# Cross-attention block with routed latent experts and a squared-ReLU feed-forward network

A Trainium2 kernel in raw Bass, and a series of changes to it. Each change is traced through the code, then its result is given.

The kernel normalises 896 rows, projects queries, keys and values, runs attention for 32 blocks of one key-value head and one batch, and then applies the output projection, a second normalisation, gated experts, a feed-forward network and a final normalisation. Each float32 operand of these matrix products is split into a high and a low float32r part: the scalar engine copies the high part, and the DVE or Pool subtracts to get the low part. The tensor engine then sums three products per tile in `three`. The sync engine streams slabs and passes queries, keys and values through DRAM, while SBUF regions such as `RB`, `FB` and `YR` are reused from phase to phase. Order between engines, and between two DVE or Pool instructions that share bytes, comes from counted semaphores, with `s_mm` for finished matmul groups and `s_ev` for drained ones.

## The inputs

The reference program's inputs, by name, type and shape:

~~~text
x: float32 [8, 112, 1024]
ctx_4096: float32 [8, 375, 1024]
L0_xattn_Wq: float32 [1024, 4096]
L0_xattn_Wk: float32 [1024, 512]
L0_xattn_Wv: float32 [1024, 512]
L0_xattn_Wo: float32 [4096, 1024]
L0_ffn_gate_w: float32 [1024, 8]
L0_ffn_up_w: float32 [1024, 2048]
L0_ffn_down_w: float32 [2048, 1024]
L0_ffn_fc1_w: float32 [1024, 512]
L0_ffn_fc2_w: float32 [512, 1024]
L0_ffn_expert_w: float32 [512, 512]
L0_ffn_ln_gamma: float32 [1024]
L0_ffn_ln_beta: float32 [1024]
~~~

## The kernel

This version passes the check below. Parts that the changes do not touch are left out, as marked.

~~~python
from contextlib import ExitStack
import concourse.bass as bass
from concourse import mybir
F32 = mybir.dt.float32
F32R = mybir.dt.float32r
ALU = mybir.AluOpType
ACT = mybir.ActivationFunctionType
AX = mybir.AxisListType
P = 128
B, SQ, HID = 8, 112, 1024
SC = 375
NH, NKV, D = 32, 4, 128
G = NH // NKV
INT, LAT, NE = 2048, 512, 8
KEYS = SC + SQ
KP = 488
KT = KP // 4
ROWS = B * SQ
RT = ROWS // P
HALF = ROWS // 2
NK = HID // P
QC = G * SQ
QT = QC // P
QA = 4 * P
SLAB = NK * P
SCALE = float(D) ** -0.5
EPS = 1e-5
T_Q = 0
T_WO = T_Q + NH
T_FC1 = T_WO + NKV * NK
T_EXP = T_FC1 + LAT // P
T_FC2 = T_EXP + LAT // P // 2
T_FFN = T_FC2 + HID // P // 2
N_SLABS = T_FFN + 4 * NK
C_LN1 = 0
C_Q = C_LN1 + 2 * RT
C_KV = C_Q + 2 * NH
C_WO = C_KV + 8 * B
C_LN2 = C_WO + NKV * 2 * NK
C_FC1 = C_LN2 + 4 * RT
C_GATE = C_FC1 + 2 * (LAT // P)
C_EXP = C_GATE + 5
C_FC2 = C_EXP + 2 * (LAT // P)
C_FFN = C_FC2 + 2 * NK
C_LN3 = C_FFN + 8 * NK
C_END = C_LN3 + 2 * RT
H_LN1 = 0
H_Q = H_LN1 + 2 * RT
H_KV = H_Q + 2 * NH
H_LN2 = H_KV + 8 * B
H_FC1 = H_LN2 + 2 * RT
H_EXP = H_FC1 + 2 * (LAT // P)
H_FFN = H_EXP + 2 * (LAT // P)
L_EXP = 0
L_FFN = L_EXP + 2 * (LAT // P)
LN2_GROUPS = [(what, r - (what == "n"), h) for r in range(RT + 1) for what in "yn" for h in range(2)
              if 0 <= r - (what == "n") < RT]
def xattn_ffn(nc, x, ctxT, slabs, wkv, gate, gamma, beta, out):
    with ExitStack() as top:
        def sb(name, cols, dt=F32):
            return top.enter_context(nc.sbuf_tensor(name, [P, cols], dt))
        def sem(name):
            return top.enter_context(nc.semaphore(name))
        def sems(name, n):
            return [sem(f"{name}{j}") for j in range(n)]
        def dram(name, shape):
            return nc.dram_tensor(name, shape, F32).ap()
# ... lines 68 to 75 left out
        RA = sb("act_region", 2 * 2 * NK * KP, F32R)
        RB = sb("mid_region", 16384, F32R)
        RC = sb("slab_split", 4 * SLAB, F32R)
        RD = sb("small_region", 2048, F32R)
        RAW = sb("slab_raw", 2 * SLAB)
        FB = sb("tile_region", 4096)
        YR = sb("y_region", NK * ROWS)
# ... lines 83 to 86 left out
        def part(t, at, n):
            return t[:, at:at + n]
        XT = [part(RA, l * NK * ROWS, NK * ROWS).rearrange("p (k n) -> p k n", k=NK) for l in range(2)]
        AT = [part(RA, l * NK * ROWS, NK * ROWS).rearrange("p (b g s) -> p b g s", b=B, g=G) for l in range(2)]
        ATf = [part(RA, l * NK * ROWS, NK * ROWS).rearrange("p (b c) -> p b c", b=B) for l in range(2)]
        HT = [[part(RA, (2 * j + l) * NK * KP, NK * KP).rearrange("p (k n) -> p k n", k=NK)
               for l in range(2)] for j in range(2)]
        PIECE = 2 * 512
        WKV = [[part(RB, (2 * j + l) * PIECE, PIECE) for l in range(2)] for j in range(8)]
        QST = [[part(RB, 12 * PIECE + (2 * s + l) * ROWS, ROWS) for l in range(2)] for s in range(2)]
        PT = [part(RB, l * 4 * QC, 4 * QC).rearrange("p (t n) -> p t n", t=4) for l in range(2)]
        at = 8 * QC
        QB = [part(RB, at + s * 2 * QC, 2 * QC) for s in range(2)]
        at += 4 * QC
        KB = [part(RB, at + s * 2 * KP, 2 * KP) for s in range(2)]
        at += 4 * KP
        VB = [part(RB, at + s * 8 * D, 8 * D) for s in range(2)]
        IN = [part(RB, l * NK * ROWS, NK * ROWS).rearrange("p (k n) -> p k n", k=NK) for l in range(2)]
        WS = [[part(RC, (2 * s + l) * SLAB, SLAB) for l in range(2)] for s in range(2)]
        KVST = [[part(RD, (2 * s + l) * 512, 512) for l in range(2)] for s in range(2)]
        GT = [part(RD, l * NK * P, NK * P).rearrange("p (k n) -> p k n", k=NK) for l in range(2)]
        RAWS = [part(RAW, s * SLAB, SLAB) for s in range(2)]
        PRAW = [part(FB, s * PIECE, PIECE) for s in range(3)] * 2 + [part(YR, s * PIECE, PIECE) for s in range(2)]
        CRAW = part(FB, 0, NK * SC).rearrange("p (k n) -> p k n", k=NK)
        PR = [part(FB, i * KP, KP) for i in range(QT)]
        XIN = [part(FB, s * HID, HID) for s in range(2)]
        XN = part(FB, 2 * HID, HID)
        BETA = part(FB, 3 * HID, HID)
        RWREP = part(FB, 0, QC).rearrange("p (r n) -> p r n", r=RT)
        LGT = part(FB, ROWS, ROWS)
        RWB = part(FB, 2048, ROWS)
        RELU = part(FB, 3008, HALF)
        SQT = part(FB, 3456, HALF)
        GAMMA = part(FB, 0, HID)
        XB = [part(FB, (1 + s) * HID, HID) for s in range(2)]
        CEN = part(FB, 3 * HID, HID)
        X7 = YR[:, :].rearrange("p (r n) -> p r n", r=RT)
        Y = YR[:, :].rearrange("p (k n) -> p k n", k=NK)
# ... lines 125 to 134 left out
        bank = [top.enter_context(nc.psum_tensor(f"bank{j}", [P, 512], F32)) for j in range(8)]
        GB = [bank[7], bank[3], bank[4], bank[5]]
        SB, TB, AV = bank[0:3], bank[3:5], bank[5:7]
        def gb(c):
            return GB[c % 4]
        s_x = sems("x_loaded", RT)
        s_raw = sems("slab_loaded", 2)
        s_piece = sems("kv_piece_loaded", 5)
        s_ctx = sem("ctx_loaded")
        s_lat = sems("latents_loaded", 2)
        s_xt = sem("xt_stored")
        s_qst = sems("q_stored", 2)
        s_kvst = sems("kv_stored", 2)
        s_qk = sems("qk_loaded", 2)
# ... lines 149 to 191 left out
        def f32(ap):
            return ap.bitcast(F32)
        @block.sync
        def _(sp):
            def slab_raw(t, s, n):
                sp.wait_ge(s_wlo, n + 1)
                sp.dma_start(RAWS[s], slabs[t]).then_inc(s_raw[s], 16)
            for r in range(RT):
                sp.dma_start(X7[:, r, :], x[r * P:(r + 1) * P, :]).then_inc(s_x[r], 16)
                if r == 1:
                    for s in range(2):
                        sp.dma_start(RAWS[s], slabs[s]).then_inc(s_raw[s], 16)
            for j in range(6):
                if j >= 3:
                    sp.wait_ge(s_plo, j - 2)
                sp.dma_start(PRAW[j], wkv[j]).then_inc(s_piece[j % 3], 16)
            sp.wait_ge(s_ev, C_Q)
            for l in range(2):
                for b in range(B):
                    sp.dma_start(xt_d[b, :, l], f32(XT[l][:, :, b * SQ:(b + 1) * SQ])).then_inc(s_xt, 16)
            for j in range(6, 8):
                sp.dma_start(PRAW[j], wkv[j]).then_inc(s_piece[j - 3], 16)
            sp.wait_ge(s_plo, 6)
            sp.dma_start(CRAW, ctxT[0]).then_inc(s_ctx, 16)
            with sp.Fori(0, NKV) as kv:
                for g in range(G):
                    m, s = kv * G + g, g % 2
                    slab_raw(T_Q + m + 2, s, T_Q + m)
                    sp.wait_ge(s_ev, C_Q + 2 * m + 2)
                    for l in range(2):
                        sp.dma_start(q_d[bass.ds(kv * B, B), :, l, g, :].rearrange("b p s -> p b s"),
                                     f32(QST[s][l]).rearrange("p (b s) -> p b s", b=B)).then_inc(s_qst[s], 16)
            def latents(b, j):
                for l in range(2):
                    sp.dma_start(f32(HT[j][l][:, :, SC:KEYS]), xt_d[b, :, l]).then_inc(s_lat[j], 16)
            def kv_batch(b, j, more):
                if more:
                    sp.wait_ge(s_mm, C_KV + 8 * b)
                    latents(b + 1, 1 - j)
                    sp.wait_ge(s_clo, b + 1)
                    sp.dma_start(CRAW, ctxT[b + 1]).then_inc(s_ctx, 16)
                for u in range(8):
                    s = u % 2
                    sp.wait_ge(s_ev, C_KV + 8 * b + u + 1)
                    if u < 4:
                        dst, src = k_d[u, b], part(RD, s * 1024, 1024)
                        sp.dma_start(dst.rearrange("p (l c) -> p l c", l=2),
                                     f32(src).rearrange("p (l c) -> p l c", l=2)[:, :, 0:KP]).then_inc(s_kvst[s], 16)
                    else:
                        for l in range(2):
                            sp.dma_start(v_d[:, b, :, l, u - 4, :].rearrange("h p d -> p h d"),
                                         f32(KVST[s][l])[0:KT, :].rearrange("p (h d) -> p h d", h=NKV)
                                         ).then_inc(s_kvst[s], 16)
            sp.wait_ge(s_mm, C_KV)
            sp.wait_ge(s_xt, 16 * 2 * B)
            latents(0, 0)
# ... lines 248 to 252 left out
            def load_qk(n, s):
                sp.dma_start(f32(QB[s]), q_f[n]).then_inc(s_qk[s], 16)
                sp.dma_start(f32(KB[s]), k_f[n]).then_inc(s_qk[s], 16)
            def load_v(n, s):
                sp.dma_start(f32(VB[s])[0:KT, :], v_f[n]).then_inc(s_v[s], 16)
            sp.wait_ge(s_mm, C_WO)
            for s in range(2):
                sp.wait_ge(s_qst[s], 16 * 2 * NH // 2)
                sp.wait_ge(s_kvst[s], 16 * B * (2 + 4))
            for n in range(2):
                load_qk(n, n)
                load_v(n, n)
            def attention_loads(n, s):
                sp.wait_ge(s_s, QT * n)
                load_qk(n + 1, 1 - s)
                sp.wait_ge(s_av, 2 * n)
                load_v(n + 1, 1 - s)
            def wo_loads(kv):
                with sp.Fori(0, NK // 2) as i:
                    for s in range(2):
                        t = T_WO + kv * NK + 2 * i + s
                        slab_raw(t + 2, s, t)
# ... lines 275 to 279 left out
            with sp.Fori(0, B // 2 - 1) as i:
                for j in range(2):
                    attention_loads((NKV - 1) * B + 2 * i + j + 1, 1 - j)
            sp.wait_ge(s_t, QT * NKV * B)
            sp.dma_start(BETA, beta.partition_broadcast(P)).then_inc(s_misc, 16)
            sp.dma_start(gate_raw[:, :], gate).then_inc(s_misc, 16)
# ... lines 286 to 294 left out
            with sp.Fori(0, (N_SLABS - T_FC1) // 2 - 1) as i:
                for s in range(2):
                    t = T_FC1 + 2 * i + s
                    slab_raw(t + 2, s, t)
            sp.wait_ge(s_lo, L_FFN + 4 * NK)
            for s in range(2):
                sp.wait_ge(s_x2st[s], 16 * ((RT + 1 - s) // 2))
# ... lines 302 to 315 left out
        def _(pool):
            pool.memset(ident[:, :], 0.0).then_inc(s_const, 1)
            pool.memset(ones[:, :], 1.0).then_inc(s_const, 1)
            pool.wait_ge(s_const, 2)
            pool.affine_select(out=ident[:, :], in_=ident[:, :], compare_op=ALU.not_equal, fill=1.0, base=0,
                               pattern=[[-1, P]], channel_multiplier=1).then_inc(s_const, 1)
            def slab_lo(t, s):
                pool.wait_ge(s_whi, t + 1)
                pool.tensor_tensor(WS[s][1], RAWS[s], f32(WS[s][0]), ALU.subtract).then_inc(s_wlo, 1)
            def slabs_lo(t0, n):
                with pool.Fori(0, n // 2) as i:
                    for j in range(2):
                        slab_lo(t0 + 2 * i + j, 1 - j)
            def ctx_lo(b, j):
                pool.wait_ge(s_chi, b + 1)
                pool.tensor_tensor(HT[j][1][:, :, 0:SC], CRAW, f32(HT[j][0][:, :, 0:SC]),
                                   ALU.subtract).then_inc(s_clo, 1)
            slab_lo(0, 0)
            slabs_lo(1, NH)
            pool.wait_ge(s_mm, C_KV)
            pool.wait_ge(s_xt, 16 * 2 * B)
            for j in range(2):
                for l in range(2):
                    pool.memset(f32(HT[j][l][:, :, KEYS:KP]), 0.0).then_inc(s_pad, 1)
            with pool.Fori(0, B // 2) as i:
                for j in range(2):
                    ctx_lo(2 * i + j, j)
            pool.wait_ge(s_plo, 8)
            pool.memset(YR[:, :], 0.0).then_inc(s_zero, 1)
            pool.wait_ge(s_clo, B)
            pool.memset(FB[:, 0:QT * KP].rearrange("p (i c) -> p i c", i=QT)[:, :, KEYS:KP], 0.0).then_inc(s_zero, 1)
            for s in range(2):
                pool.wait_ge(s_kvst[s], 16 * B * (2 + 4))
            pool.memset(f32(RD[:, :]), 0.0).then_inc(s_gz, 1)
            def p_normalise(n):
                for i in range(QT):
                    pool.wait_ge(s_rec, QT * n + i + 1)
                    pool.tensor_tensor(PR[i], PR[i], rrow[:, i:i + 1].broadcast_to([P, KP]),
                                       ALU.mult).then_inc(s_pn, 1)
# ... lines 355 to 361 left out
            slabs_lo(T_WO + 1 + (NKV - 1) * NK, NK)
            pool.wait_ge(s_misc, 32)
            for r in range(RT):
                pool.wait_ge(s_xn, RT + r + 1)
                pool.tensor_tensor(XIN[r % 2], XIN[r % 2], BETA, ALU.add).then_inc(s_x2b, 1)
            slabs_lo(T_FC1 + 1, N_SLABS - T_FC1 - 2)
            slab_lo(N_SLABS - 1, 1)
        @block.scalar
        def _(act):
            def slab_hi(t, s, c):
                act.wait_ge(s_raw[s], 16 * (t // 2 + 1) if isinstance(t, int) else t[1])
                act.wait_ge(s_mm, c)
                act.activation(WS[s][0], RAWS[s], ACT.Copy).then_inc(s_whi, 1)
            def loads(t0, i):
                return (None, 16 * (t0 // 2 + 1) + 16 * i)
            def hi(c, dst, src, scale=1.0):
                act.wait_ge(s_mm, c + 1)
                act.activation(dst, src, ACT.Copy, scale=scale).then_inc(s_hi, 1)
            def sqrt_var(r, n):
                act.wait_ge(s_agg, n + 1)
                act.activation(sd[:, r:r + 1], mv[:, r, 1:2], ACT.Sqrt, bias=eps_ap).then_inc(s_sd, 1)
            def xt_hi(r, h, c):
                hi(c, XT[0][:, 4 * h:4 * h + 4, r * P:(r + 1) * P],
                   gb(c)[:, :].rearrange("p (k n) -> p k n", k=4))
# ... lines 386 to 394 left out
            for j in range(6):
                act.wait_ge(s_piece[j % 3], 16 * (j // 3 + 1))
                act.activation(WKV[j][0], PRAW[j], ACT.Copy).then_inc(s_phi, 1)
            with act.Fori(0, NH // 2) as i:
                for s in range(2):
                    m = 2 * i + s
                    slab_hi(loads(T_Q + 2 * s, i), 1 - s, C_Q + 2 * m)
                    act.wait_ge(s_qst[s], 32 * i)
                    for h in range(2):
                        c = C_Q + 2 * s + h
                        hi(C_Q + 2 * m + h, QST[s][0][:, h * HALF:(h + 1) * HALF], gb(c)[:, 0:HALF], SCALE)
            for s in range(2):
                act.wait_ge(s_qst[s], 16 * 2 * NH // 2)
            for j in range(6, 8):
                act.wait_ge(s_piece[j - 3], 16)
                act.activation(WKV[j][0], PRAW[j], ACT.Copy).then_inc(s_phi, 1)
            def ctx_hi(b, j, c):
                act.wait_ge(s_ctx, 16 * (b + 1))
                act.wait_ge(s_mm, c)
                act.activation(HT[j][0][:, :, 0:SC], CRAW, ACT.Copy).then_inc(s_chi, 1)
            def kv_hi(b, j, before, more):
                if more:
                    ctx_hi(b + 1, 1 - j, C_KV + 8 * b)
                for u in range(8):
                    s, c = u % 2, C_KV + u
                    p, n = (P, KP) if u < 4 else (KT, 512)
                    act.wait_ge(s_kvst[s], before + [0, 0, 16, 16, 32, 32, 64, 64][u])
                    hi(C_KV + 8 * b + u, KVST[s][0][0:p, 0:n], gb(c)[0:p, 0:n])
            act.wait_ge(s_xt, 16 * 2 * B)
            ctx_hi(0, 0, C_KV)
            with act.Fori(0, B // 2 - 1) as i:
                for j in range(2):
                    kv_hi(2 * i + j, j, (2 * i + j) * 96, True)
            kv_hi(B - 2, 0, (B - 2) * 96, True)
            kv_hi(B - 1, 1, (B - 1) * 96, False)
            def exp(n, i):
                act.wait_ge(s_max, QT * n + i + 1)
                act.activation(PR[i][:, 0:KEYS], SB[i % 3][:, 0:KEYS], ACT.Exp, bias=negmax[:, i:i + 1],
                               accum_out=rowsum[:, i:i + 1]).then_inc(s_exp, 1)
            def attention(n, b, scores, av):
                for i in range(QT):
                    if av:
                        act.wait_ge(s_t, QT * (n - 1) + i + 1)
                        act.activation(PT[0][0:KT, :, i * P:(i + 1) * P],
                                       TB[i % 2][0:KT, :].rearrange("p (t n) -> p t n", t=4),
                                       ACT.Copy).then_inc(s_pth, 1)
                    if scores and i >= 1:
                        exp(n, i - 1)
                if scores:
                    exp(n, QT - 1)
                if av:
                    for a, (lo, up) in enumerate(((0, QA), (QA, QC))):
                        act.wait_ge(s_av, 2 * (n - 1) + a + 1)
                        act.activation(ATf[0][:, b, lo:up], AV[a][:, 0:up - lo], ACT.Copy).then_inc(s_avh, 1)
            def wo_slabs(kv):
                with act.Fori(0, NK // 2) as i:
                    for s in range(2):
                        slab_hi((None, 16 * (T_WO // 2 + 1 + s) + 16 * (kv * (NK // 2) + i)), 1 - s,
                                C_WO + kv * 2 * NK + 4 * i + 2 * s)
# ... lines 454 to 468 left out
            def to_inner(c, j, h, dst):
                hi(c, dst[:, j, h * HALF:(h + 1) * HALF], gb(c)[:, 0:HALF])
# ... lines 471 to 514 left out
        def _(dve):
            chain = [0]
            def link(ins):
                chain[0] += 1
                ins.then_inc(s_link, 1)
                dve.wait_ge(s_link, chain[0])
            def lo(c, h, dst, src, hi_of):
                dve.wait_ge(s_hi, h + 1)
                dve.tensor_tensor(dst, src, f32(hi_of), ALU.subtract).then_inc(s_ev, 1)
            def xt_lo(r, h, c, nh):
                at = (slice(None), slice(4 * h, 4 * h + 4), slice(r * P, (r + 1) * P))
                lo(c, nh, XT[1][at], gb(c)[:, :].rearrange("p (k n) -> p k n", k=4), XT[0][at])
            def mean_var(r, n, halves):
                for h in range(2):
                    ins = dve.bn_stats(stats[:, 6 * h:6 * h + 6], halves[h])
                link(ins)
                dve.bn_aggr(mv[:, r, :], stats).then_inc(s_agg, 1)
                dve.wait_ge(s_agg, n + 1)
            def reciprocal_sd(r, n):
                dve.wait_ge(s_sd, n + 1)
                link(dve.reciprocal(rs[:, r:r + 1], sd[:, r:r + 1]))
            def normalise(r, n, dst, src):
                reciprocal_sd(r, n)
                dve.tensor_scalar(dst, src, mv[:, r, 0:1], rs[:, r:r + 1], ALU.subtract, ALU.mult).then_inc(s_xn, 1)
            link(dve.memset(small[:, 208:209], EPS))
            for r in range(RT + 2):
                if r < RT:
                    dve.wait_ge(s_x[r], 16)
                    mean_var(r, r, [X7[:, r, 0:512], X7[:, r, 512:1024]])
                if 1 <= r <= RT:
                    normalise(r - 1, r - 1, X7[:, r - 1, :], X7[:, r - 1, :])
                if r >= 2:
                    for h in range(2):
                        c = C_LN1 + 2 * (r - 2) + h
                        xt_lo(r - 2, h, c, H_LN1 + 2 * (r - 2) + h)
            def piece_lo(j):
                dve.wait_ge(s_phi, j + 1)
                dve.tensor_tensor(WKV[j][1], PRAW[j], f32(WKV[j][0]), ALU.subtract).then_inc(s_plo, 1)
            for j in range(6):
                piece_lo(j)
            with dve.Fori(0, NH // 2) as i:
                for s in range(2):
                    for h in range(2):
                        dve.wait_ge(s_hi, H_Q + 4 * i + 2 * s + h + 1)
                        cols = slice(h * HALF, (h + 1) * HALF)
                        dve.scalar_tensor_tensor(out=QST[s][1][:, cols], in0=gb(C_Q + 2 * s + h)[:, 0:HALF],
                                                 scalar=SCALE, in1=f32(QST[s][0][:, cols]),
                                                 op0=ALU.mult, op1=ALU.subtract).then_inc(s_ev, 1)
            for j in range(6, 8):
                piece_lo(j)
# ... lines 565 to 569 left out
            def reciprocal_sum(n, i):
                dve.wait_ge(s_exp, QT * n + i + 1)
                dve.reciprocal(rrow[:, i:i + 1], rowsum[:, i:i + 1]).then_inc(s_rec, 1)
            def attention(n, b, scores, av):
                for i in range(QT):
                    if av:
                        dve.wait_ge(s_pth, QT * (n - 1) + i + 1)
                        cols = slice(i * P, (i + 1) * P)
                        dve.tensor_tensor(PT[1][0:KT, :, cols], TB[i % 2][0:KT, :].rearrange("p (t n) -> p t n", t=4),
                                          f32(PT[0][0:KT, :, cols]), ALU.subtract).then_inc(s_ptl, 1)
                    if scores:
                        dve.wait_ge(s_s, QT * n + i + 1)
                        dve.reduce_max(negmax[:, i:i + 1], SB[i % 3][:, 0:KEYS], AX.X,
                                       negate=True).then_inc(s_max, 1)
                        if i >= 2:
                            reciprocal_sum(n, i - 2)
                if scores:
                    for i in range(QT - 2, QT):
                        reciprocal_sum(n, i)
                if av:
                    for a, (first, end) in enumerate(((0, QA), (QA, QC))):
                        dve.wait_ge(s_avh, 2 * (n - 1) + a + 1)
                        dve.tensor_tensor(ATf[1][:, b, first:end], AV[a][:, 0:end - first],
                                          f32(ATf[0][:, b, first:end]), ALU.subtract).then_inc(s_avl, 1)
            def add_to_y(c, c_static, m, h):
                dve.wait_ge(s_mm, c + 1)
                cols = slice(h * HALF, (h + 1) * HALF)
                dve.tensor_tensor(Y[:, m, cols], Y[:, m, cols], gb(c_static)[:, 0:HALF], ALU.add).then_inc(s_ev, 1)
            def y_slabs(c0, c_static):
                with dve.Fori(0, NK // 2) as i:
                    for s in range(2):
                        for h in range(2):
                            add_to_y(c0 + 4 * i + 2 * s + h, c_static + 2 * s + h, 2 * i + s, h)
# ... lines 603 to 613 left out
            for g, (what, r, h) in enumerate(LN2_GROUPS):
                c, cols = C_LN2 + g, slice(512 * h, 512 * h + 512)
                if what == "y":
                    dve.wait_ge(s_mm, c + 1)
                    if h == 0:
                        dve.wait_ge(s_xin[r % 2], 16 * (r // 2 + 1))
                    dve.tensor_tensor(XIN[r % 2][:, cols], XIN[r % 2][:, cols], gb(c)[:, :], ALU.add).then_inc(s_ev, 1)
                    if h == 1:
                        dve.wait_ge(s_ev, c + 1)
                        mean_var(r, RT + r, [XIN[r % 2][:, 0:512], XIN[r % 2][:, 512:1024]])
                        if r >= 1:
                            dve.wait_ge(s_mm, C_LN2 + 4 * r + 2)
                        normalise(r, RT + r, XN, XIN[r % 2])
                else:
                    xt_lo(r, h, c, nh)
                    nh += 1
            dve.wait_ge(s_phi, 9)
            dve.tensor_tensor(GT[1][:, :, 0:NE], gate_raw[:, :].rearrange("p (k e) -> p k e", k=NK),
                              f32(GT[0][:, :, 0:NE]), ALU.subtract).then_inc(s_gs, 1)
            def inner_lo(c, nh, m, h):
                cols = slice(h * HALF, (h + 1) * HALF)
                lo(c, nh, IN[1][:, m, cols], gb(c)[:, 0:HALF], IN[0][:, m, cols])
# ... lines 636 to 640 left out
            for h in range(2):
                c = C_GATE + h
                dve.wait_ge(s_mm, c + 1)
                dve.tensor_copy(LGT[0:NE, h * HALF:(h + 1) * HALF], gb(c)[0:NE, 0:HALF]).then_inc(s_ev, 1)
            c = C_GATE + 2
            dve.wait_ge(s_mm, c + 1)
            dve.tensor_copy(lg, gb(c)[:, 0:RT * NE]).then_inc(s_ev, 1)
            dve.wait_ge(s_ev, c + 1)
            for r in range(RT):
                ins = dve.max(top8[:, r * NE:(r + 1) * NE], lg[:, r * NE:(r + 1) * NE])
# ... lines 651 to 653 left out
            for r in range(RT):
                dve.tensor_scalar(RWREP[:, r, :], ones[:, :], rw[:, r:r + 1], None, ALU.mult).then_inc(s_rw, 1)
            for a, (first, end) in enumerate(((0, QA), (QA, QC))):
                dve.wait_ge(s_mm, C_GATE + 4 + a)
                dve.tensor_copy(RWB[:, first:end], gb(C_GATE + 3 + a)[:, 0:end - first]).then_inc(s_ev, 1)
            dve.wait_ge(s_ev, C_EXP)
            for m in range(LAT // P):
                for h in range(2):
                    c, cols = C_EXP + 2 * m + h, slice(h * HALF, (h + 1) * HALF)
                    dve.wait_ge(s_mm, c + 1)
                    dve.wait_ge(s_lo, L_EXP + 2 * m + h)
                    dve.tensor_tensor(SQT, gb(c)[:, 0:HALF], RWB[:, cols], ALU.mult).then_inc(s_ev, 1)
                    dve.wait_ge(s_hi, H_EXP + 2 * m + h + 1)
                    dve.tensor_tensor(IN[1][:, 4 + m, cols], SQT, f32(IN[0][:, 4 + m, cols]),
                                      ALU.subtract).then_inc(s_lo, 1)
            for m in range(NK):
                for h in range(2):
                    c = C_FC2 + 2 * m + h
                    dve.wait_ge(s_mm, c + 1)
                    dve.tensor_copy(Y[:, m, h * HALF:(h + 1) * HALF], gb(c)[:, 0:HALF]).then_inc(s_ev, 1)
            with dve.Fori(0, 2) as f:
                with dve.Fori(0, NK // 2) as i:
                    for s in range(2):
                        for h in range(2):
                            n = f * 2 * NK + 4 * i + 2 * s + h
                            cols = slice(h * HALF, (h + 1) * HALF)
                            dve.wait_ge(s_lo, L_FFN + n)
                            dve.wait_ge(s_relu, n + 1)
                            dve.scalar_tensor_tensor(out=SQT, in0=gb(C_FFN + 2 * s + h)[:, 0:HALF], scalar=0.0,
                                                     in1=RELU, op0=ALU.max, op1=ALU.mult).then_inc(s_ev, 1)
                            dve.wait_ge(s_hi, H_FFN + n + 1)
                            dve.tensor_tensor(IN[1][:, 2 * i + s, cols], SQT, f32(IN[0][:, 2 * i + s, cols]),
                                              ALU.subtract).then_inc(s_lo, 1)
                y_slabs(C_FFN + 2 * NK + f * 4 * NK, C_FFN)
            dve.wait_ge(s_gamma, 16)
            for r in range(RT):
                s, c = r % 2, C_LN3 + 2 * r
                dve.wait_ge(s_mm, c + 2)
                mean_var(r, 2 * RT + r, [gb(c)[:, :], gb(c + 1)[:, :]])
                reciprocal_sd(r, 2 * RT + r)
                for h in range(2):
                    cols = slice(512 * h, 512 * h + 512)
                    ins = dve.scalar_tensor_tensor(out=CEN[:, cols], in0=gb(c + h)[:, :], scalar=mv[:, r, 0:1],
                                                   in1=GAMMA[:, cols], op0=ALU.subtract, op1=ALU.mult)
                    ins.then_inc(s_ev, 1)
                dve.wait_ge(s_ev, c + 2)
                dve.wait_ge(s_xin[s], 16 * ((RT + 1 - s) // 2 + r // 2 + 1))
                dve.scalar_tensor_tensor(out=XB[s], in0=CEN, scalar=rs[:, r:r + 1], in1=XB[s],
                                         op0=ALU.mult, op1=ALU.add).then_inc(s_o, 1)
        @block.tensor
        def _(pe):
            def bank_free(c):
                pe.wait_ge(s_ev, c - 3)
            def three(out_ap, w, a, first, last):
                pe.matmul(out_ap, w[0], a[0], start=first, stop=False)
                pe.matmul(out_ap, w[0], a[1], start=False, stop=False)
                return pe.matmul(out_ap, w[1], a[0], start=False, stop=last)
            def slab_tile(s, act_hl, cols, k0, nk, w0, c, c_static):
                bank_free(c)
                for k in range(nk):
                    w = [WS[s][l][:, (w0 + k) * P:(w0 + k + 1) * P] for l in range(2)]
                    last = three(cols(gb(c_static)), w, [act_hl(l, k0 + k) for l in range(2)], k == 0, k == nk - 1)
                last.then_inc(s_mm, 1)
            def half_of(tiles, h):
                return lambda l, k: tiles[l][:, k, h * HALF:(h + 1) * HALF]
            def whole(b_):
                return b_[:, 0:HALF]
            def transposes(c, src):
                if c >= 4:
                    bank_free(c)
                for k in range(4):
                    last = pe.transpose(gb(c)[:, k * P:(k + 1) * P], src(k), ident[:, :])
                last.then_inc(s_mm, 1)
# ... lines 727 to 740 left out
            def wkv(which, k, l, first, n):
                return WKV[which * 4 + k // 2][l][:, (k % 2) * 512 + first:(k % 2) * 512 + first + n]
            with pe.Fori(0, B // 2) as i:
                for j in range(2):
# ... lines 745 to 747 left out
                    for u in range(8):
                        bank_free(C_KV + 8 * b + u)
                        dst = gb(C_KV + u)
                        for k in range(NK):
# ... lines 752 to 754 left out
                            else:
                                last = three(dst[0:KT, :], [HT[j][l][:, k, (u - 4) * KT:(u - 3) * KT] for l in range(2)],
                                             [wkv(1, k, l, 0, 512) for l in range(2)], k == 0, k == NK - 1)
                        last.then_inc(s_mm, 1)
            def av(s, a, ts):
                first, end = ((0, QA), (QA, QC))[a]
                for t in ts:
                    last = three(AV[a][:, 0:end - first],
                                 [VB[s][0:KT, (l * 4 + t) * D:(l * 4 + t + 1) * D] for l in range(2)],
                                 [PT[l][0:KT, t, first:end] for l in range(2)], t == 0, t == 3)
                return last
            def attention(n, s, loads, scores, with_av):
                for i in range(QT):
                    if with_av:
                        pe.wait_ge(s_pn, QT * (n - 1) + i + 1)
                        pe.wait_ge(s_ptl, QT * (n - 1) + max(i - 1, 0))
                        for t in range(4):
                            last = pe.transpose(TB[i % 2][0:KT, t * P:(t + 1) * P], PR[i][:, t * KT:(t + 1) * KT],
                                                ident[:, :])
                        last.then_inc(s_t, 1)
                    if scores:
                        if i == 0:
                            pe.wait_ge(s_qk[s], loads)
                        if i >= 3 or with_av:
                            pe.wait_ge(s_exp, QT * n + max(i - 2, 0))
                        three(SB[i % 3][:, 0:KP], [QB[s][:, l * QC + i * P:l * QC + (i + 1) * P] for l in range(2)],
                              [KB[s][:, l * KP:(l + 1) * KP] for l in range(2)], True, True).then_inc(s_s, 1)
                    if with_av:
                        if i == 4:
                            pe.wait_ge(s_v[1 - s], loads_of_v(n, s))
                            pe.wait_ge(s_ptl, QT * (n - 1) + 4)
                            pe.wait_ge(s_avl, 2 * (n - 1))
                            av(1 - s, 0, [0])
                        if i == 5:
                            av(1 - s, 0, [1, 2])
                        if i == 6:
                            av(1 - s, 0, [3]).then_inc(s_av, 1)
                            pe.wait_ge(s_ptl, QT * n)
                            av(1 - s, 1, range(4)).then_inc(s_av, 1)
            def loads_of_v(n, s):
                return 8 * (n + 1) if s == 1 else 8 * n
            def loads_of_qk(n, s):
                return 16 * (n + 1) if s == 1 else 16 * (n + 2)
            def wo_slabs(kv):
                with pe.Fori(0, NK // 2) as i:
                    pe.wait_ge(s_avl, 2 * B * (kv + 1))
                    for s in range(2):
                        m = 2 * i + s
                        pe.wait_ge(s_wlo, T_WO + kv * NK + m + 1)
                        for h in range(2):
                            slab_tile(s, lambda l, k: AT[l][:, 4 * h:4 * h + 4, k, :],
                                      lambda b_: b_[:, 0:HALF].rearrange("p (b s) -> p b s", b=4),
                                      0, G, 0, C_WO + kv * 2 * NK + 2 * m + h, C_WO + 2 * s + h)
            pe.wait_ge(s_ev, C_WO)
            attention(0, 0, 32, True, False)
            with pe.Fori(0, NKV - 1) as kv:
                with pe.Fori(0, B // 2) as i:
                    pe.wait_ge(s_ev, C_WO + kv * 2 * NK)
                    for j in range(2):
                        n = kv * B + 2 * i + j + 1
                        attention(n, 1 - j, loads_of_qk(n, 1 - j), True, True)
                wo_slabs(kv)
            pe.wait_ge(s_ev, C_WO + (NKV - 1) * 2 * NK)
            with pe.Fori(0, B // 2 - 1) as i:
                for j in range(2):
                    n = (NKV - 1) * B + 2 * i + j + 1
                    attention(n, 1 - j, loads_of_qk(n, 1 - j), True, True)
            n = NKV * B - 1
            attention(n, 1, loads_of_qk(n, 1), True, True)
            attention(n + 1, 0, 0, False, True)
            wo_slabs(NKV - 1)
            pe.wait_ge(s_ev, C_LN2)
            for g, (what, r, h) in enumerate(LN2_GROUPS):
                if what == "y":
                    transposes(C_LN2 + g, lambda k: Y[:, 4 * h + k, r * P:(r + 1) * P])
                else:
                    pe.wait_ge(s_xn, RT + r + 1)
                    transposes(C_LN2 + g, lambda k: XN[:, (4 * h + k) * P:(4 * h + k + 1) * P])
            pe.wait_ge(s_ev, C_FC1)
            for m in range(LAT // P):
                pe.wait_ge(s_wlo, T_FC1 + m + 1)
# ... lines 836 to 839 left out
            for h in range(2):
                c = C_GATE + h
                bank_free(c)
                for k in range(NK):
                    last = three(gb(c)[:, 0:HALF], [GT[l][:, k, :] for l in range(2)],
                                 [XT[l][:, k, h * HALF:(h + 1) * HALF] for l in range(2)], k == 0, k == NK - 1)
                last.then_inc(s_mm, 1)
            c = C_GATE + 2
            pe.wait_ge(s_ev, C_GATE + 2)
# ... lines 849 to 852 left out
            for a, tiles in enumerate((range(0, 4), range(4, RT))):
                c = C_GATE + 3 + a
                bank_free(c)
                for r in tiles:
                    last = pe.transpose(gb(c)[:, (r % 4) * P:(r % 4 + 1) * P], RWREP[:, r, :], ident[:, :])
                last.then_inc(s_mm, 1)
            for m in range(LAT // P):
                t = T_EXP + m // 2
                pe.wait_ge(s_wlo, t + 1)
                for h in range(2):
                    c = C_EXP + 2 * m + h
                    slab_tile(t % 2, half_of(IN, h), whole, 0, 4, 4 * (m % 2), c, c)
            pe.wait_ge(s_lo, L_FFN)
            for m in range(NK):
                t = T_FC2 + m // 2
                pe.wait_ge(s_wlo, t + 1)
                for h in range(2):
                    c = C_FC2 + 2 * m + h
                    slab_tile(t % 2, half_of(IN, h), whole, 4, 4, 4 * (m % 2), c, c)
            with pe.Fori(0, 2) as f:
                for n, tiles in enumerate((XT, IN)):
                    with pe.Fori(0, NK // 2) as i:
                        if n == 1:
                            pe.wait_ge(s_lo, L_FFN + 2 * NK * (f + 1))
                        for s in range(2):
                            m = 2 * i + s
                            pe.wait_ge(s_wlo, T_FFN + (2 * f + n) * NK + m + 1)
                            for h in range(2):
                                slab_tile(s, half_of(tiles, h), whole, 0, NK, 0,
                                          C_FFN + (2 * f + n) * 2 * NK + 2 * m + h, C_FFN + 2 * s + h)
            pe.wait_ge(s_ev, C_LN3)
            for r in range(RT):
                for h in range(2):
                    transposes(C_LN3 + 2 * r + h, lambda k: Y[:, 4 * h + k, r * P:(r + 1) * P])
def kernel(x, ctx_4096, L0_xattn_Wq, L0_xattn_Wk, L0_xattn_Wv, L0_xattn_Wo, L0_ffn_gate_w, L0_ffn_up_w,
# ... lines 888 to 892 left out
    def tiles(w, nk, per):
        w = np.asarray(w)
        k, m = w.shape
        a = w.reshape(k // (nk * P), nk, P, m // (per * P), per, P)
        return a.transpose(0, 3, 2, 4, 1, 5).reshape(-1, P, per * nk * P)
# ... lines 898 to 911 left out
    for name, a in laid.items():
        a = np.ascontiguousarray(a)
        arrays[f"in_{name}"] = a
        args.append(nc.dram_tensor(f"in_{name}", a.shape, mb.dt.from_np(a.dtype), kind="ExternalInput").ap())
    args.append(nc.dram_tensor("out", (ROWS, HID), mb.dt.float32, kind="ExternalOutput").ap())
# ... lines 917 to 920 left out
~~~

## The check

Each version is built for the chip and then run in the instruction-level simulator with its race detector on. The run must end, and the outputs must be finite and agree with the reference within bounds. A version can fail by a data race (a PSUM bank conflict among them), a semaphore race, a deadlock, NaN or inf, wrong values, a read of memory that it has not written, or a refusal by the build. The simulator fills memory that was never written with NaN and refuses most reads of bytes that still belong to an earlier tile.

## Change 1, to the kernel above

~~~diff
--- before.py
+++ after.py
@@ -657,11 +657,11 @@
                 dve.wait_ge(s_mm, C_GATE + 4 + a)
                 dve.tensor_copy(RWB[:, first:end], gb(C_GATE + 3 + a)[:, 0:end - first]).then_inc(s_ev, 1)
             dve.wait_ge(s_ev, C_EXP)
+            n_lo = L_EXP
             for m in range(LAT // P):
                 for h in range(2):
                     c, cols = C_EXP + 2 * m + h, slice(h * HALF, (h + 1) * HALF)
                     dve.wait_ge(s_mm, c + 1)
-                    dve.wait_ge(s_lo, L_EXP + 2 * m + h)
                     dve.tensor_tensor(SQT, gb(c)[:, 0:HALF], RWB[:, cols], ALU.mult).then_inc(s_ev, 1)
                     dve.wait_ge(s_hi, H_EXP + 2 * m + h + 1)
                     dve.tensor_tensor(IN[1][:, 4 + m, cols], SQT, f32(IN[0][:, 4 + m, cols]),
~~~

The change removes the DVE's wait on `s_lo` before each write of `SQT` in the expert loop and adds a variable `n_lo` that nothing shown reads. Two things are to be checked: whether each multiply into `SQT` follows the DVE's own earlier subtract that reads `SQT`, and whether the wait on `s_hi` places the scalar engine's read of `SQT` before the next overwrite.

`LAT // P` is 4, so the loop makes eight passes over the single buffer `SQT`. Each pass multiplies into it, raising `s_ev`, and then subtracts from it, raising `s_lo`. After the subtract of `m = 0, h = 0`, the pass `m = 0, h = 1` awaits only `dve.wait_ge(s_mm, c + 1)`, which is 249, and multiplies into `SQT` again.

The tensor engine reaches 249 through `pe.wait_ge(s_wlo, t + 1)` and `bank_free(c)`, which asks `s_ev` for 245. Its operands are rows 0 to 3 of `IN`, while the subtract writes row 4. No count on that path contains `s_lo`, and no printed line reads `n_lo`, so no semaphore places the subtract's read before the overwrite.

The `s_hi` wait asks for 165 in the first pass and stands before the subtract, so the scalar engine's increment precedes the next multiply and that place holds. On a chip the DVE's queue is strict FIFO, so the multiply starts behind the subtract. The detector still requires a semaphore, so the second multiply into `SQT` is a data race.

Verdict: it fails with a data race.

Result: the version failed with a data race.

~~~text
RaceCondition: Single-core race (core 0)
WRITE(tile_region) without proper synchronization with prior op READ(tile_region) which is DVE instruction #1080, but this WRITE is only synchronized with DVE instructions through #1079.
Prior Instruction I-2778 : DVE TensorTensor wait:S[hi_of_group]>=165 out=[dt.float32r@mid_region_set+10752:[[16384, 128], [1, 448]]] in=[dt.float32@tile_region_set+3456:[[4096, 128], [1, 448]], dt.float32@mid_region_set+3584:[[16384, 128], [1, 448]]] op=AluOpType.subtract  update:S[lo_of_tile]++1
Current Instruction I-2780 : DVE TensorTensor wait:S[group_done]>=249 out=[dt.float32@tile_region_set+3456:[[4096, 128], [1, 448]]] in=[dt.float32@bank7_set:[[512, 128], [1, 448]], dt.float32@tile_region_set+2496:[[4096, 128], [1, 448]]] op=AluOpType.mult  update:S[group_taken]++1
~~~

## Change 2, to the kernel above

~~~diff
--- before.py
+++ after.py
@@ -24,6 +24,7 @@
 QA = 4 * P
 SLAB = NK * P
 SCALE = float(D) ** -0.5
+FREE = 16
 EPS = 1e-5
 T_Q = 0
 T_WO = T_Q + NH
@@ -257,8 +258,8 @@
                 sp.dma_start(f32(VB[s])[0:KT, :], v_f[n]).then_inc(s_v[s], 16)
             sp.wait_ge(s_mm, C_WO)
             for s in range(2):
-                sp.wait_ge(s_qst[s], 16 * 2 * NH // 2)
-                sp.wait_ge(s_kvst[s], 16 * B * (2 + 4))
+                sp.wait_ge(s_qst[s], FREE + 16 * 2 * NH // 2)
+                sp.wait_ge(s_kvst[s], FREE + 16 * B * (2 + 4))
             for n in range(2):
                 load_qk(n, n)
                 load_v(n, n)
@@ -319,6 +320,8 @@
             pool.wait_ge(s_const, 2)
             pool.affine_select(out=ident[:, :], in_=ident[:, :], compare_op=ALU.not_equal, fill=1.0, base=0,
                                pattern=[[-1, P]], channel_multiplier=1).then_inc(s_const, 1)
+            for n, (free, count) in enumerate([*((q, FREE) for q in (*s_qst, *s_kvst)), (s_avl, 1)]):
+                pool.memset(small[:, 212 + n:213 + n], 0.0).then_inc(free, count)
             def slab_lo(t, s):
                 pool.wait_ge(s_whi, t + 1)
                 pool.tensor_tensor(WS[s][1], RAWS[s], f32(WS[s][0]), ALU.subtract).then_inc(s_wlo, 1)
@@ -345,7 +348,7 @@
             pool.wait_ge(s_clo, B)
             pool.memset(FB[:, 0:QT * KP].rearrange("p (i c) -> p i c", i=QT)[:, :, KEYS:KP], 0.0).then_inc(s_zero, 1)
             for s in range(2):
-                pool.wait_ge(s_kvst[s], 16 * B * (2 + 4))
+                pool.wait_ge(s_kvst[s], FREE + 16 * B * (2 + 4))
             pool.memset(f32(RD[:, :]), 0.0).then_inc(s_gz, 1)
             def p_normalise(n):
                 for i in range(QT):
@@ -404,7 +407,7 @@
                         c = C_Q + 2 * s + h
                         hi(C_Q + 2 * m + h, QST[s][0][:, h * HALF:(h + 1) * HALF], gb(c)[:, 0:HALF], SCALE)
             for s in range(2):
-                act.wait_ge(s_qst[s], 16 * 2 * NH // 2)
+                act.wait_ge(s_qst[s], FREE + 16 * 2 * NH // 2)
             for j in range(6, 8):
                 act.wait_ge(s_piece[j - 3], 16)
                 act.activation(WKV[j][0], PRAW[j], ACT.Copy).then_inc(s_phi, 1)
@@ -418,7 +421,7 @@
                 for u in range(8):
                     s, c = u % 2, C_KV + u
                     p, n = (P, KP) if u < 4 else (KT, 512)
-                    act.wait_ge(s_kvst[s], before + [0, 0, 16, 16, 32, 32, 64, 64][u])
+                    act.wait_ge(s_kvst[s], FREE + before + [0, 0, 16, 16, 32, 32, 64, 64][u])
                     hi(C_KV + 8 * b + u, KVST[s][0][0:p, 0:n], gb(c)[0:p, 0:n])
             act.wait_ge(s_xt, 16 * 2 * B)
             ctx_hi(0, 0, C_KV)
@@ -767,7 +770,8 @@
                 for i in range(QT):
                     if with_av:
                         pe.wait_ge(s_pn, QT * (n - 1) + i + 1)
-                        pe.wait_ge(s_ptl, QT * (n - 1) + max(i - 1, 0))
+                        if i >= 2:
+                            pe.wait_ge(s_ptl, QT * (n - 1) + i - 1)
                         for t in range(4):
                             last = pe.transpose(TB[i % 2][0:KT, t * P:(t + 1) * P], PR[i][:, t * KT:(t + 1) * KT],
                                                 ident[:, :])
@@ -783,7 +787,7 @@
                         if i == 4:
                             pe.wait_ge(s_v[1 - s], loads_of_v(n, s))
                             pe.wait_ge(s_ptl, QT * (n - 1) + 4)
-                            pe.wait_ge(s_avl, 2 * (n - 1))
+                            pe.wait_ge(s_avl, 1 + 2 * (n - 1))
                             av(1 - s, 0, [0])
                         if i == 5:
                             av(1 - s, 0, [1, 2])
@@ -797,7 +801,7 @@
                 return 16 * (n + 1) if s == 1 else 16 * (n + 2)
             def wo_slabs(kv):
                 with pe.Fori(0, NK // 2) as i:
-                    pe.wait_ge(s_avl, 2 * B * (kv + 1))
+                    pe.wait_ge(s_avl, 1 + 2 * B * (kv + 1))
                     for s in range(2):
                         m = 2 * i + s
                         pe.wait_ge(s_wlo, T_WO + kv * NK + m + 1)
~~~

The change adds Pool memsets that credit `s_qst`, `s_kvst` and `s_avl`, raises several waits on them to match, and drops the `s_ptl` wait for `i` below 2. Two things are to be checked: whether `TB[0]` and `TB[1]` are drained before the first transposes of each `attention` call, and whether `act.wait_ge(s_qst[s], 32 * i)` covers both earlier stores from `QST[s]`.

`QT` is 7, and the DVE raises `s_ptl` once per `i` after reading `TB[i % 2]`, behind the scalar engine's `s_pth`. The preceding call with `with_av` passed `pe.wait_ge(s_ptl, QT * n)` at `i == 6`, which equals `QT * (n - 1)` of the present call. Where projection groups used banks 3 and 4 in between, `pe.wait_ge(s_ev, C_WO + kv * 2 * NK)` stands first. Both tiles are drained.

Pool puts 16 on `s_qst[s]`, and each pass adds 32 through two stores, so `32 * i` is reached after 2i - 1 stores. The wait alone leaves one store open. In front of it, however, `slab_hi(loads(T_Q + 2 * s, i), 1 - s, C_Q + 2 * m)` awaits slab m + 1, whose load the sync engine issues in pass m - 1, behind the stores of m - 2.

That load spans 128 partitions and so uses all 16 DMA engines. The Trainium skill's "DMA: Bandwidth & Descriptors" states that an engine's completion increment lands only after all its earlier writes. Both stores have ended before `QST[s]` is refilled.

Verdict: it passes the check.

Result: the version passed the check.

## Change 3, on top of change 2

~~~diff
--- before.py
+++ after.py
@@ -402,12 +402,12 @@
                 for s in range(2):
                     m = 2 * i + s
                     slab_hi(loads(T_Q + 2 * s, i), 1 - s, C_Q + 2 * m)
-                    act.wait_ge(s_qst[s], 32 * i)
+                    act.wait_ge(s_qst[s], FREE + 32 * i)
                     for h in range(2):
                         c = C_Q + 2 * s + h
                         hi(C_Q + 2 * m + h, QST[s][0][:, h * HALF:(h + 1) * HALF], gb(c)[:, 0:HALF], SCALE)
             for s in range(2):
-                act.wait_ge(s_qst[s], FREE + 16 * 2 * NH // 2)
+                act.wait_ge(s_qst[s], 16 * 2 * NH // 2)
             for j in range(6, 8):
                 act.wait_ge(s_piece[j - 3], 16)
                 act.activation(WKV[j][0], PRAW[j], ACT.Copy).then_inc(s_phi, 1)
~~~

The change adds `FREE` to the scalar engine's `s_qst` wait inside the query loop and takes it out of the wait after that loop. Two things are to be checked: whether both stores from `QST[s]` finish before the loop refills it, and whether every store from `QST` has finished before `WKV[6]` and `WKV[7]` are written over the same region.

Pool adds 16 to `s_qst[s]`, and every pass of the query loop adds 32 through two stores. Before pass `i` the semaphore can hold at most 16 + 32i, because the stores of pass `i` wait for `s_ev` of that pass. `act.wait_ge(s_qst[s], FREE + 32 * i)` asks for exactly that sum, so both stores have ended before the refill.

`WKV[6][0]` starts at column 12 * `PIECE` of `RB`, as `QST[0][0]` does. It spans 1024 columns: all 896 of `QST[0][0]` and 128 of `QST[0][1]`. Each semaphore receives 32 stores, 512, and with the credit 528. The wait after the loop asks for `16 * 2 * NH // 2`, 512, which is the credit and 31 stores.

Before m = 30 stores from `QST[0]`, the value is 496. Its two stores are then in flight together, and either one brings 512. The last `slab_hi` awaits slab 32, loaded ahead of those stores, and the `s_piece` loads were issued before the loop. The wait can therefore pass after either increment, with a store still reading columns that `WKV[6]` overwrites.

Verdict: it fails with a semaphore race.

Result: the version failed with a semaphore race.

~~~text
SemaphoreRace: Activation (I-1172) waits for semaphore $118 q_stored0 >= 512, which can be met by SP (I-255) (incremented it to 512) and also by SP (I-260) (incremented it to 528): on hardware the wait may pass after either.
~~~

## Change 4, to the kernel above

~~~diff
--- before.py
+++ after.py
@@ -139,7 +139,7 @@
             return GB[c % 4]
         s_x = sems("x_loaded", RT)
         s_raw = sems("slab_loaded", 2)
-        s_piece = sems("kv_piece_loaded", 5)
+        s_piece = sems("kv_piece_loaded", 3)
         s_ctx = sem("ctx_loaded")
         s_lat = sems("latents_loaded", 2)
         s_xt = sem("xt_stored")
@@ -210,7 +210,7 @@
                 for b in range(B):
                     sp.dma_start(xt_d[b, :, l], f32(XT[l][:, :, b * SQ:(b + 1) * SQ])).then_inc(s_xt, 16)
             for j in range(6, 8):
-                sp.dma_start(PRAW[j], wkv[j]).then_inc(s_piece[j - 3], 16)
+                sp.dma_start(PRAW[j], wkv[j]).then_inc(s_piece[j % 3], 16)
             sp.wait_ge(s_plo, 6)
             sp.dma_start(CRAW, ctxT[0]).then_inc(s_ctx, 16)
             with sp.Fori(0, NKV) as kv:
@@ -406,7 +406,7 @@
             for s in range(2):
                 act.wait_ge(s_qst[s], 16 * 2 * NH // 2)
             for j in range(6, 8):
-                act.wait_ge(s_piece[j - 3], 16)
+                act.wait_ge(s_piece[j % 3], 16 * (j // 3 + 1))
                 act.activation(WKV[j][0], PRAW[j], ACT.Copy).then_inc(s_phi, 1)
             def ctx_hi(b, j, c):
                 act.wait_ge(s_ctx, 16 * (b + 1))
@@ -524,12 +524,11 @@
             def xt_lo(r, h, c, nh):
                 at = (slice(None), slice(4 * h, 4 * h + 4), slice(r * P, (r + 1) * P))
                 lo(c, nh, XT[1][at], gb(c)[:, :].rearrange("p (k n) -> p k n", k=4), XT[0][at])
-            def mean_var(r, n, halves):
+            def mean_var(r, halves):
                 for h in range(2):
                     ins = dve.bn_stats(stats[:, 6 * h:6 * h + 6], halves[h])
                 link(ins)
                 dve.bn_aggr(mv[:, r, :], stats).then_inc(s_agg, 1)
-                dve.wait_ge(s_agg, n + 1)
             def reciprocal_sd(r, n):
                 dve.wait_ge(s_sd, n + 1)
                 link(dve.reciprocal(rs[:, r:r + 1], sd[:, r:r + 1]))
@@ -540,7 +539,7 @@
             for r in range(RT + 2):
                 if r < RT:
                     dve.wait_ge(s_x[r], 16)
-                    mean_var(r, r, [X7[:, r, 0:512], X7[:, r, 512:1024]])
+                    mean_var(r, [X7[:, r, 0:512], X7[:, r, 512:1024]])
                 if 1 <= r <= RT:
                     normalise(r - 1, r - 1, X7[:, r - 1, :], X7[:, r - 1, :])
                 if r >= 2:
@@ -620,9 +619,9 @@
                     dve.tensor_tensor(XIN[r % 2][:, cols], XIN[r % 2][:, cols], gb(c)[:, :], ALU.add).then_inc(s_ev, 1)
                     if h == 1:
                         dve.wait_ge(s_ev, c + 1)
-                        mean_var(r, RT + r, [XIN[r % 2][:, 0:512], XIN[r % 2][:, 512:1024]])
+                        mean_var(r, [XIN[r % 2][:, 0:512], XIN[r % 2][:, 512:1024]])
                         if r >= 1:
-                            dve.wait_ge(s_mm, C_LN2 + 4 * r + 2)
+                            dve.wait_ge(s_mm, C_LN2 + 4 * r)
                         normalise(r, RT + r, XN, XIN[r % 2])
                 else:
                     xt_lo(r, h, c, nh)
@@ -657,11 +656,11 @@
                 dve.wait_ge(s_mm, C_GATE + 4 + a)
                 dve.tensor_copy(RWB[:, first:end], gb(C_GATE + 3 + a)[:, 0:end - first]).then_inc(s_ev, 1)
             dve.wait_ge(s_ev, C_EXP)
+            n_lo = L_EXP
             for m in range(LAT // P):
                 for h in range(2):
                     c, cols = C_EXP + 2 * m + h, slice(h * HALF, (h + 1) * HALF)
                     dve.wait_ge(s_mm, c + 1)
-                    dve.wait_ge(s_lo, L_EXP + 2 * m + h)
                     dve.tensor_tensor(SQT, gb(c)[:, 0:HALF], RWB[:, cols], ALU.mult).then_inc(s_ev, 1)
                     dve.wait_ge(s_hi, H_EXP + 2 * m + h + 1)
                     dve.tensor_tensor(IN[1][:, 4 + m, cols], SQT, f32(IN[0][:, 4 + m, cols]),
@@ -677,7 +676,6 @@
                         for h in range(2):
                             n = f * 2 * NK + 4 * i + 2 * s + h
                             cols = slice(h * HALF, (h + 1) * HALF)
-                            dve.wait_ge(s_lo, L_FFN + n)
                             dve.wait_ge(s_relu, n + 1)
                             dve.scalar_tensor_tensor(out=SQT, in0=gb(C_FFN + 2 * s + h)[:, 0:HALF], scalar=0.0,
                                                      in1=RELU, op0=ALU.max, op1=ALU.mult).then_inc(s_ev, 1)
@@ -689,7 +687,7 @@
             for r in range(RT):
                 s, c = r % 2, C_LN3 + 2 * r
                 dve.wait_ge(s_mm, c + 2)
-                mean_var(r, 2 * RT + r, [gb(c)[:, :], gb(c + 1)[:, :]])
+                mean_var(r, [gb(c)[:, :], gb(c + 1)[:, :]])
                 reciprocal_sd(r, 2 * RT + r)
                 for h in range(2):
                     cols = slice(512 * h, 512 * h + 512)
@@ -797,7 +795,6 @@
                 return 16 * (n + 1) if s == 1 else 16 * (n + 2)
             def wo_slabs(kv):
                 with pe.Fori(0, NK // 2) as i:
-                    pe.wait_ge(s_avl, 2 * B * (kv + 1))
                     for s in range(2):
                         m = 2 * i + s
                         pe.wait_ge(s_wlo, T_WO + kv * NK + m + 1)
@@ -808,11 +805,12 @@
             pe.wait_ge(s_ev, C_WO)
             attention(0, 0, 32, True, False)
             with pe.Fori(0, NKV - 1) as kv:
+                pe.wait_ge(s_ev, C_WO + kv * 2 * NK)
                 with pe.Fori(0, B // 2) as i:
-                    pe.wait_ge(s_ev, C_WO + kv * 2 * NK)
                     for j in range(2):
                         n = kv * B + 2 * i + j + 1
                         attention(n, 1 - j, loads_of_qk(n, 1 - j), True, True)
+                pe.wait_ge(s_avl, 2 * B * (kv + 1))
                 wo_slabs(kv)
             pe.wait_ge(s_ev, C_WO + (NKV - 1) * 2 * NK)
             with pe.Fori(0, B // 2 - 1) as i:
@@ -822,6 +820,7 @@
             n = NKV * B - 1
             attention(n, 1, loads_of_qk(n, 1), True, True)
             attention(n + 1, 0, 0, False, True)
+            pe.wait_ge(s_avl, 2 * NKV * B)
             wo_slabs(NKV - 1)
             pe.wait_ge(s_ev, C_LN2)
             for g, (what, r, h) in enumerate(LN2_GROUPS):
@@ -871,9 +870,9 @@
                     slab_tile(t % 2, half_of(IN, h), whole, 4, 4, 4 * (m % 2), c, c)
             with pe.Fori(0, 2) as f:
                 for n, tiles in enumerate((XT, IN)):
+                    if n == 1:
+                        pe.wait_ge(s_lo, L_FFN + 2 * NK * (f + 1))
                     with pe.Fori(0, NK // 2) as i:
-                        if n == 1:
-                            pe.wait_ge(s_lo, L_FFN + 2 * NK * (f + 1))
                         for s in range(2):
                             m = 2 * i + s
                             pe.wait_ge(s_wlo, T_FFN + (2 * f + n) * NK + m + 1)
~~~

The change shares three `s_piece` semaphores among all pieces, removes waits on `s_agg` and `s_lo`, lowers the `s_mm` count before `XN` is written, and moves several tensor-engine waits out of loops. Two things are to be checked: whether each count on `s_piece[j % 3]` proves that its own piece landed, and whether `XN` is rewritten only after its earlier transposes end.

Pieces 0, 3 and 6 now share `s_piece[0]`. Piece 6 is issued behind `s_plo` at 3 and `s_ev` at 14, and neither shows that the scalar engine has passed its wait of 32 for piece 3. For `XN`, `C_LN2 + 4 * r` leaves out groups 4r and 4r + 1, the transposes that read it. Both places are faulty, but both lie after the first normalisation.

An earlier fault stands in `mean_var`. Its two `bn_stats` write `stats`, `link` awaits the second, and `bn_aggr` reads all 12 columns and raises `s_agg`. The DVE no longer awaits `s_agg`.

At r = 0 no `normalise` follows. At r = 1 the DVE awaits `dve.wait_ge(s_x[r], 16)`, a count of a load, and its first `bn_stats` writes `stats[:, 0:6]`. The `s_sd` wait, which would include `s_agg`, belongs to `normalise(r - 1, r - 1, X7[:, r - 1, :], X7[:, r - 1, :])`, which comes after that write. No semaphore orders the write behind the read of `bn_aggr`, so the data race is met here, among the DVE's first instructions.

Verdict: it fails with a data race.

Result: the version failed with a data race.

~~~text
RaceCondition: Single-core race (core 0)
WRITE(small) without proper synchronization with prior op READ(small) which is DVE instruction #4, but this WRITE is only synchronized with DVE instructions through #3.
Prior Instruction I-2003 : DVE BNStatsAggregate wait:S[vector_chain]>=2 out=[dt.float32@small_set+16:[[224, 128], [1, 2]]] in=[dt.float32@small_set:[[224, 128], [1, 12]]]  update:S[stats_done]++1
Current Instruction I-2005 : DVE BNStats wait:S[x_loaded1]>=16 out=[dt.float32@small_set:[[224, 128], [1, 6]]] in=[dt.float32@y_region_set+1024:[[7168, 128], [1, 512]]] 
~~~

## Change 5, on top of change 2

~~~diff
--- before.py
+++ after.py
@@ -402,7 +402,7 @@
                 for s in range(2):
                     m = 2 * i + s
                     slab_hi(loads(T_Q + 2 * s, i), 1 - s, C_Q + 2 * m)
-                    act.wait_ge(s_qst[s], 32 * i)
+                    act.wait_ge(s_qst[s], FREE + 32 * i)
                     for h in range(2):
                         c = C_Q + 2 * s + h
                         hi(C_Q + 2 * m + h, QST[s][0][:, h * HALF:(h + 1) * HALF], gb(c)[:, 0:HALF], SCALE)
~~~

The change adds `FREE` to the count of `s_qst[s]` that the scalar engine awaits in the query loop. Two things are to be checked: whether the first pass can always get its count from the Pool memsets, and whether the count on later passes means that both earlier stores from `QST[s]` have finished before it is refilled.

Before the five crediting memsets, Pool writes `ident` and `ones`, awaits `pool.wait_ge(s_const, 2)` and runs `affine_select`. The count of 2 comes from its own first two memsets, so Pool waits for no other engine before it adds `FREE`, 16, to `s_qst[0]` and `s_qst[1]`. The scalar engine's first pass asks for 16 + 0, and the credit alone supplies it.

`G` is 8, so `s = g % 2` equals m % 2, and every second m stores from `QST[s]` with two transfers of 16. Before pass `i` that makes 2i stores, 32i, and with the credit 16 + 32i. The wait asks for `FREE + 32 * i`, the same number.

No later store can stand in for a missing one. The sync engine awaits `sp.wait_ge(s_ev, C_Q + 2 * m + 2)` before storing m, and the DVE raises `s_ev` for m only behind the `s_hi` of this very refill. The count therefore needs every earlier store. The DVE's write of `QST[s][1]` follows the same `s_hi`, so both halves are refilled only after their stores have ended.

Verdict: it passes the check.

Result: the version passed the check.

## Change 6, on top of change 5

~~~diff
--- before.py
+++ after.py
@@ -787,7 +787,7 @@
                         if i == 4:
                             pe.wait_ge(s_v[1 - s], loads_of_v(n, s))
                             pe.wait_ge(s_ptl, QT * (n - 1) + 4)
-                            pe.wait_ge(s_avl, 1 + 2 * (n - 1))
+                            pe.wait_ge(s_avl, 2 * (n - 1))
                             av(1 - s, 0, [0])
                         if i == 5:
                             av(1 - s, 0, [1, 2])
@@ -801,7 +801,7 @@
                 return 16 * (n + 1) if s == 1 else 16 * (n + 2)
             def wo_slabs(kv):
                 with pe.Fori(0, NK // 2) as i:
-                    pe.wait_ge(s_avl, 1 + 2 * B * (kv + 1))
+                    pe.wait_ge(s_avl, 2 * B * (kv + 1))
                     for s in range(2):
                         m = 2 * i + s
                         pe.wait_ge(s_wlo, T_WO + kv * NK + m + 1)
~~~

The change takes the 1 out of both tensor-engine counts on `s_avl`, while Pool's credit of 1 stays. Two things are to be checked: whether `AV[0]` and `AV[1]` are fully read by the DVE before `av` writes them again, and whether every subtract into `ATf[1]` has finished before `wo_slabs` reads `AT`.

The DVE raises `s_avl` twice per block, and Pool's credit adds 1, so `2 * (n - 1)` is met after 2(n - 1) - 1 subtracts. In front of it stands `pe.wait_ge(s_ptl, QT * (n - 1) + 4)`. Those subtracts belong to the DVE's next call, behind its reads of `AV`. The Trainium skill's "PSUM — Partial Sum Buffer" gives the VectorE queue as strict FIFO, so both `AV` banks have been read before `av` rewrites them.

`wo_slabs(0)` awaits `2 * B * (kv + 1)`, 16. Eight blocks owe 16 increments, 17 with the credit, so 16 is met after 15. The missing one is block 7, a = 1. The fifteenth subtract awaited `s_avh` at 15, so the scalar engine's sixteenth copy, into `ATf[0][:, b, lo:up]` with columns 512 to 895, is open as well.

At m = 0, h = 1, `slab_tile` reads batches 4 to 7, and k = 4 covers columns 448 to 559 of batch 7. `bank_free` asks `s_ev` only for 140, long reached, and the `s_wlo` wait asks only for 33, which slab 32 gave in the query phase. The matmul reads `AT[0]` unordered with that copy: a data race.

Verdict: it fails with a data race.

Result: the version failed with a data race.

~~~text
RaceCondition: Single-core race (core 0)
READ(act_region) without proper synchronization with prior op WRITE(act_region) which is Activation instruction #333, but this READ is only synchronized with Activation instructions through #332.
Prior Instruction I-1476 : ACT Activation out=[dt.float32r@act_region_set:R[Activation_tmp_1474][[15616, 128], [1, 384]]] in=[dt.float32@bank6_set:[[512, 128], [1, 384]], 0, 1, 0] func=ActivationFunctionType.Copy  update:S[av_hi]++1
Current Instruction I-4176 :  PE Matmult out=[dt.float32@bank5_set:[[512, 128], [1, 448]]] in=[dt.float32r@act_region_set+4032:[[15616, 128], [896, 4], [1, 112]], dt.float32r@slab_split_set+512:[[4096, 128], [1, 128]]] start_tensor_calc=False stop_tensor_calc=False tile_size=(128, 128) tile_position=(0, 0) 
~~~

## Change 7, on top of change 5

~~~diff
--- before.py
+++ after.py
@@ -770,8 +770,7 @@
                 for i in range(QT):
                     if with_av:
                         pe.wait_ge(s_pn, QT * (n - 1) + i + 1)
-                        if i >= 2:
-                            pe.wait_ge(s_ptl, QT * (n - 1) + i - 1)
+                        pe.wait_ge(s_ptl, QT * (n - 1) + max(i - 1, 0))
                         for t in range(4):
                             last = pe.transpose(TB[i % 2][0:KT, t * P:(t + 1) * P], PR[i][:, t * KT:(t + 1) * KT],
                                                 ident[:, :])
~~~

The change makes the tensor engine await `s_ptl` before the transposes of every `i`, with the count `QT * (n - 1) + max(i - 1, 0)`. Two things are to be checked: whether the DVE can reach that count without waiting on those same transposes, and whether the count means that `TB[i % 2]` has been read by the scalar engine and the DVE before it is rewritten.

The DVE raises `s_ptl` seven times per block, once after each subtract that reads `TB[i % 2]`. For i = 0 and 1 the count is `QT * (n - 1)`, the total of the blocks before n - 1: zero for n = 1, and otherwise already awaited by `pe.wait_ge(s_ptl, QT * n)` at `i == 6` of the preceding call. For i of 2 or more it is `QT * (n - 1) + i - 1`, which ends with subtract i - 2. That subtract needs `s_pth` and `s_t` for transposes i - 2 and, before it on the DVE, `s_s` for scores i - 3. The tensor engine issued all of these before this wait, so no circle closes.

Transposes i write `TB[i % 2]`, last written by transposes i - 2, whose reader is the subtract just counted. At i = 0 and 1 the last readers are subtracts 6 and 5 of the block before, within `QT * (n - 1)`.

Each subtract follows `dve.wait_ge(s_pth, QT * (n - 1) + i + 1)`, raised after the scalar engine's read. Projection groups in banks 3 and 4 are drained by `pe.wait_ge(s_ev, C_WO + kv * 2 * NK)`. Each `TB` tile is free when it is rewritten.

Verdict: it passes the check.

Result: the version passed the check.
